# A change to a kernel

A Trainium2 kernel in raw Bass. Each change is traced through the code before it is run; then its result is given, and at the end why.

## The inputs

From the reference program:

~~~python
kernel_name = 'mk_gnn_resnorm_d4_gnn_r8_887f20'
~~~

The reference program's inputs, by name, type and shape:

~~~text
x: float32 [1250, 1024]
src: int32 [21250]
dst: int32 [21250]
L0_gnn_qmask: float32 [50, 60, 2]
L0_gnn_W1: float32 [1024, 512]
L0_gnn_b1: float32 [512]
L0_gnn_gate_w: float32 [4, 1024, 1]
L0_gnn_gate_b: float32 [4, 1]
L1_gnn_W_self0: float32 [1024, 1024]
L1_gnn_W_neigh0: float32 [1024, 1024]
L1_gnn_b0: float32 [1024]
L1_gnn_W_self1: float32 [1024, 1024]
L1_gnn_W_neigh1: float32 [1024, 1024]
L1_gnn_b1: float32 [1024]
L2_gnn_W: float32 [1024, 1024]
L2_gnn_a: float32 [1, 2048]
L3_gnn_W: float32 [1024, 1024]
L3_gnn_b: float32 [1024]
~~~

## The kernel

This version passes the check below. Parts that the changes do not touch are left out, as marked.

~~~python
import numpy as np
import concourse.bass as bass
from concourse import mybir
from contextlib import ExitStack
from dataclasses import dataclass
from itertools import accumulate
N, D, E = 1250, 1024, 21250
T = 125
NT = N // T
NC = E // T
HW = 512
PER = E // N
REACH = 18
RING = 8
BATCH = 10
HEAD = 4
HINT = 30
PAIRS = (T + 1) // 2
ZERO = NT * REACH
WHOLE = 12582912.0
NSLOT = 8
PARTS = ((0, HW // 2), (HW // 2, HW))
CUTS = ((0, 42), (42, 84), (84, 125))
BLOCK = [(T * b + u, T * b + w) for b in range(NT) for u, w in CUTS]
NB = len(BLOCK)
KEYS = 42 * NT
WIN = [(round((T * c + T // 2) / PER) - REACH, round((T * c + T // 2) / PER) + REACH) for c in range(NC)]
SPAN = [[b for b in range(NB) if BLOCK[b][0] <= hi and lo < BLOCK[b][1]] for lo, hi in WIN]
C_FIRST = [min(c for c in range(NC) if b in SPAN[c]) for b in range(NB)]
C_LAST = [max(c for c in range(NC) if b in SPAN[c]) for b in range(NB)]
X0_AT = [2 * k for k in range(8)]
X_FROM = 16
X_UNITS = 64
X_AT = [X_FROM + u * (NC - X_FROM) // X_UNITS for u in range(X_UNITS)]
X_END = [X_AT[8 * n + 7] for n in range(8)]
@dataclass
class Job:
    kind: str
    d: int = 0
    half: int = 0
    layer: int = 0
    w: int = -1
    second: bool = False
class Waiter:
    def __init__(self, eng):
        self.eng, self.seen = eng, {}
    def wait_ge(self, sem, v):
        if v > self.seen.get(id(sem), 0):
            self.eng.wait_ge(sem, v)
            self.seen[id(sem)] = v
def schedule():
    jobs = [Job("x1", n, w=0) for n in range(NT)]
    for k in range(4):
        jobs += [Job("gate", d, layer=k) for d in range(NT)]
    pairs = [("mean", 0), ("mean", 1), ("self", 0), ("self", 1), ("self", 2), ("self", 3)]
    for n in range(2, 8):
        pairs += [("mean", n), ("self", n + 2)]
# ... lines 58 to 71 left out
JOBS = schedule()
NJ = len(JOBS)
def numbered(*kinds):
    at = [j for j, job in enumerate(JOBS) if job.kind in kinds]
    return at, {j: i for i, j in enumerate(at)}
XJ, XI = numbered("x1", "z", "self")
MJ, MI = numbered("gate", "mean", "att", "kept", "loop")
TJ, TI = numbered("gate", "att", "kept")
AJ, AI = numbered("gate", "mean", "att", "loop")
EJ, EI = numbered("gate", "att")
LAST_X = {}
for _j, _job in enumerate(JOBS):
    if _job.w >= 0:
        LAST_X[_job.w] = _j
FIRST_X = {h: next(j for j, job in enumerate(JOBS) if job.w == h) for h in LAST_X}
NH = len(LAST_X)
def finishes(j):
    job = JOBS[j]
    if job.kind == "gate" and job.layer == 3:
        return 0
    if job.layer == 2 and job.second and job.half == 1:
        return 1
    if job.kind == "kept":
        return 2
    if job.kind == "loop" and job.half == 1:
        return 3
    return None
FJ = [j for j in range(NJ) if finishes(j) is not None]
FI = {j: i for i, j in enumerate(FJ)}
PJ = [j for j, job in enumerate(JOBS) if job.kind in ("gate", "att", "kept", "loop") or job.second]
PI = {j: i for i, j in enumerate(PJ)}
J0 = {k: next(j for j, job in enumerate(JOBS) if job.kind == "gate" and job.layer == k) for k in range(4)}
LAST_GATE = J0[3] + NT - 1
LAST_ORDER = (8, 9) + tuple(range(8))
ESPLIT = {J0[k] + d for k in range(4) for d in range(2)}
MSPLIT = {J0[k] for k in range(4)}
EARLY, REST = 0, 1
def blocks_of(j, part):
    return slice(NT - 2, NT) if part else slice(0, NT - 2)
ECUM = list(accumulate(1 + (j in ESPLIT) for j in EJ))
MCUM = list(accumulate(1 + (j in MSPLIT) for j in MJ))
def e_done(j):
    return ECUM[EI[j]] + (j in ESPLIT and JOBS[j].d == 0)
def e_early(j):
    return ECUM[EI[j]] - 1 - JOBS[j].d
def mul_done(j):
    return ECUM[EI[j]] if j in (J0[0], J0[0] + 1) else e_done(j)
def mul_early(j):
    return ECUM[EI[j]] - 1 if j in (J0[0], J0[0] + 1) else e_early(j)
def m_done(j):
    return MCUM[MI[j]]
def z_generation(job):
    if job.kind == "gate":
        return job.layer
    if job.layer in (1, 2):
        return 4 + 2 * (job.layer - 1) + job.half
    return (8 if job.layer == 3 else 10) + job.half
def z_index(job):
    if job.kind == "x1":
        return job.d
    return NT * z_generation(job) + job.d
LOAD_AT = {}
FIRST_AT = {}
SUM_AT, EXP_AT = {}, {}
for _j, _job in enumerate(JOBS):
    if _j > J0[0]:
        FIRST_AT.setdefault(_j - 2, []).append(_j)
# ... lines 139 to 142 left out
ATT = [_j for _j, _job in enumerate(JOBS) if _job.kind == "att"]
def t_slot(j):
    if JOBS[j].kind == "gate":
        return TI[j] % 2
    return JOBS[j].d % (3 if JOBS[j].kind == "att" else 2)
T_BEFORE = {j: next((i for i in reversed(TJ[:TI[j]]) if t_slot(i) == t_slot(j)), None) for j in TJ}
def staging(g):
    if g < 8:
        return g if g < 6 else g + 2
    if g < 16:
        return (0, 1, 6, 7, 2, 3, 4, 5)[g - 8]
    if g < 72:
        return g % 8 if g % 8 < 6 else g % 8 + 4
    return g % 8 % 6 if g < 80 else g % 2
STAGE_AT, SLAB_AT = {}, {}
LAST_SLABS = set()
SPLIT_AHEAD = {LAST_X[8] + 1, LAST_X[8] + 2}
# ... lines 160 to 176 left out
def banks():
    idle, had, held, bank, before = list(range(6)), [None] * 6, {}, {}, {}
    for j, job in enumerate(JOBS):
        if job.kind == "x1":
            b = 4 + j % 2
# ... lines 182 to 196 left out
BANK, BEFORE = banks()
LAST_BANKS = (BANK[NJ - 1], BANK[NJ - 3])
PARTNER = {}
for _j, _job in enumerate(JOBS):
    if _job.second:
        PARTNER[_j] = next(i for i, o in enumerate(JOBS) if o.kind in ("mean", "self") and o.kind != _job.kind
                           and (o.d, o.half, o.layer) == (_job.d, _job.half, _job.layer))
W2_AT = {}
for _j, _job in enumerate(JOBS):
    if _job.layer == 1 and _job.half == 0 and (_job.kind == "self" or (_job.kind == "z" and _job.d > 3)):
        W2_AT[_j] = len(W2_AT)
def r_uses():
    of, by, n = {}, {}, 0
    for j, job in enumerate(JOBS):
        many = (0, 2, 1, 1)[job.layer] if job.kind == "gate" else \
            1 if (job.layer == 2 and job.second) or job.kind in ("att", "kept", "loop") or j in W2_AT else 0
        of[j] = list(range(n, n + many))
        for i in of[j]:
            by[i] = j
        n += many
    return of, by
R_OF, R_BY = r_uses()
ROWS = {7: range(4, 8), 9: range(8, 10)}
def at_group(b, n):
    return 3 * b + n + (b == NT - 1)
ROW_GROUP = 3 * (NT - 1)
def tail_groups():
    of, all_ = {}, [6 + i % 2 for i in range(3 * NT + 1)]
    amid = {}
    for j, job in enumerate(JOBS):
        f = finishes(j)
        if j and finishes(j - 1) == 1:
# ... lines 229 to 250 left out
GROUPS, GROUP_BANK, AMID = tail_groups()
def tail_turn(j):
    return j + 3 + (finishes(j) == 1 and JOBS[j].d >= NT - 2)
TAIL_AT = {}
for _j in range(NT - 3, NJ):
    TAIL_AT.setdefault(tail_turn(_j), []).append(_j)
AMID_AT = {tail_turn(j) + 1: j for j in AMID}
TAIL_FIRST = {j for j in FJ if finishes(j) == 1 or finishes(j) == 0 and j + 3 < LAST_GATE}
def same_bank_before(i):
    return next((k for k in range(i - 1, -1, -1) if GROUP_BANK[k] == GROUP_BANK[i]), None)
STORES = [j for j in range(NJ) if any(w not in ("row", "rows", "wc") for _, w, _ in GROUPS[j])]
WC_GROUPS = [i for j in range(NJ) for i, w, _ in GROUPS[j] if w == "wc"]
STORE = {j: i for i, j in enumerate(STORES)}
def gnn_program(nc, xT, x, es, ed, W1, b1, gw, gb, Ws0, Wn0, b0, Ws1, Wn1, bb1, W2, a2, W3, b3, out):
    f32, fr, bf, f16 = mybir.dt.float32, mybir.dt.float32r, mybir.dt.bfloat16, mybir.dt.float16
    i16, i32 = mybir.dt.int16, mybir.dt.int32
    ALU, ACT = mybir.AluOpType, mybir.ActivationFunctionType
    AXX = mybir.AxisListType.X
    FMAX = 3.0e38
    def dram(name, shape, dt):
        return nc.dram_tensor(name, shape, dt, kind="Internal").ap()
# ... lines 272 to 279 left out
    WHALF = [W1]
# ... lines 281 to 287 left out
    with ctx:
        def sb(name, shape, dt, c=None):
            return (c or ctx).enter_context(nc.sbuf_tensor(name, shape, dt))
        def sem(name):
            return ctx.enter_context(nc.semaphore(name))
        te, ve, ac, po, sy = nc.tensor, nc.vector, nc.scalar, nc.gpsimd, nc.sync
        wh = [sb(f"wh{i}", [128, HW], fr) for i in range(NSLOT)]
        wl = [sb(f"wl{i}", [128, HW], fr) for i in range(NSLOT)]
# ... lines 296 to 298 left out
        XL = [sb(f"xl{i}", [128, 2 * HW], fr) for i in range(2)]
# ... lines 300 to 303 left out
        DEG = sb("DEG", [T, NT], f32)
        DEG3 = sb("DEG3", [T, NT, 3], f32)
        DD, DR, DT = (sb(f"DD{i}", [T, 2, NT], f32) for i in range(3))
        DIS, D3 = DR[:, 0, :], DR[:, 1, :]
        DEGI = sb("DEGI", [T, NT], f32)
        sm = sb("sm", [128, 16], f32)
        flags = sb("flags", [1, 2], i32)
        WC = sb("WC", [128, 2, 8], f32)
        WP = sb("WP", [128, 2, 2, 8], f32)
        GB = sb("GB", [128, 4], f32)
        PQ = [[sb(f"P{i}", [T, NT], f32), sb(f"Q{i}", [T, NT], f32)] for i in range(2)]
        RS = sb("RS", [T, NT], f32)
# ... lines 316 to 318 left out
        bank = [ctx.enter_context(nc.psum_tensor(f"bank{i}", [128, HW], f32)) for i in range(8)]
        Zh = sb("Zh", [T, NT, HW], fr)
        Zl = sb("Zl", [T, NT, HW], fr)
        GF = sb("G", [128, NT, HW], f32)
        G = GF[0:T, :, :]
        GW = sb("GW", [128, 2, D], f32)
        B = sb("B", [128, HW], f32)
        GSF = sb("GSF", [128, D], bf)
# ... lines 327 to 329 left out
        TF = [sb(f"Tt{i}", [128, NT * T], f32) for i in range(2)]
# ... lines 331 to 333 left out
        PB = sb("PB", [T, NT, T], f32)
        ca = ExitStack()
        ei = sb("ei", [T, 2, NC], i32, ca)
        mid, off, hi, lo, key, kb = (sb(n, [T, NC], f32, ca) for n in ("mid", "off", "hi", "lo", "key", "kb"))
        lo16 = sb("lo16", [T, NC, 2], f16, ca)
        iot = sb("iot", [T, KEYS], f16, ca)
        oK = [sb(f"oK{i}", [T, KEYS], bf, ca) for i in range(RING)]
        oL = [sb(f"oL{i}", [T, BATCH, T + 1], bf, ca) for i in range(2)]
        zz = sb("zz", [128, HW], bf, ca)
        Af = [sb(f"Af{i}", [T, NT, T], f32, ca) for i in range(2)]
        AF16 = [sb(f"A16{i}", [128, NT, T], i16, ca) for i in range(2)]
        AT16 = [sb(f"AT16{i}", [128, NT, T], i16, ca) for i in range(2)]
        A16 = [t[0:T, :, :] for t in AF16]
        ca.close()
        Mh += [sb(f"Mh{i}", [T, NT, T], fr) for i in (1, 2)]
        Ml += [sb(f"Ml{i}", [T, NT, T], fr) for i in (1, 2)]
        RF = [sb(f"R{i}", [128, HW], f32) for i in range(4)]
        UF = [sb(f"U{i}", [128, HW], f32) for i in range(2)]
        R, U = [r[0:T, :] for r in RF], [u[0:T, :] for u in UF]
        XB = sb("XO", [128, 2 * D], f32)
        XF = [XB[:, i * D:(i + 1) * D] for i in range(2)]
        XO = [t[0:T, :] for t in XF]
        T3 = [TF[0][:], TF[1][:], XB[:, 0:NT * T]]
        Tt.append(XB[0:T, 0:NT * T].rearrange("p (a c) -> p a c", c=T))
        XT = [sb(f"XT{i}", [128, 8, T], f32) for i in range(2)]
        ZA = [(Zh[:, n, :], Zl[:, n, :]) for n in range(NT)]
        ZB = [(wh[n][0:T, :], wl[n][0:T, :]) for n in range(NSLOT)] + [(t[0:T, 0:HW], t[0:T, HW:2 * HW]) for t in XL]
        STG = [ws[0][:], ws[1][:]] + [TF[i // 2][:, (i % 2) * HW:(i % 2) * HW + HW] for i in range(4)] + [u[:] for u in UF] + \
# ... lines 362 to 377 left out
        d_or = [sem(f"d_or{i}") for i in range(2)]
        s_pad, s_p, s_zz = sem("s_pad"), sem("s_p"), sem("s_zz")
        s_pool0, s_flag, s_a16, s_ok, s_ol, s_ch, s_ev = (sem(n) for n in (
            "s_pool0", "s_flag", "s_a16", "s_ok", "s_ol", "s_ch", "s_ev"))
# ... lines 382 to 396 left out
        def chain(e, ins):
            own[e] += 1
            ins.then_inc(s_own[e], 1)
        def t_release(q, j):
            if j is None:
                return
            q.wait_ge(s_ml, m_done(j))
            if JOBS[j].kind == "att":
                q.wait_ge(s_half, JOBS[j].d + 1)
                m_stored(q, j)
        def m_stored(q, j):
            d = JOBS[j].d
            q.wait_ge(d_m[d % 3], 16 * (d // 3 + 1))
# ... lines 410 to 424 left out
        def r_landed(q, i):
            q.wait_ge(d_r[i % 4], 16 * (i // 4 + 1))
        def build_over(q):
            q.wait_ge(s_ch, NC)
            q.wait_ge(s_te, 3 * NT + 1)
            q.wait_ge(s_a16, NT)
            for i in range(2):
                q.wait_ge(d_a[i], 16 * (NT // 2))
                q.wait_ge(d_at[i], 16 * (NT // 2))
        def row_group(k, d):
            if k:
                return GROUPS[J0[k - 1] + d][0][0]
            return ROW_GROUP if d < 4 else GROUPS[next(j for j in ROWS if d in ROWS[j])][0][0]
        def z_tile(z):
            g, n = divmod(z, NT)
            return (ZB if g in (1, 3) else ZA)[n]
        def stored(q, j):
            i = STORE[j]
            q.wait_ge(d_xt[i % 2], 16 * (i // 2 + 1))
        def x_stored(q, j):
            i = FI[j]
            q.wait_ge(d_xo[i % 2], 16 * (i // 2 + 1))
        def bank_free(q, j):
            o = BEFORE[j]
            if o is None:
                return
            if JOBS[o].kind == "x1":
                q.wait_ge(s_g, JOBS[o].d + 1)
            elif JOBS[o].kind == "z":
                q.wait_ge(s_zl, z_index(JOBS[o]) + 1)
            else:
                q.wait_ge(s_post, PI[o] + 1)
        def slab_split(q, g):
            q.wait_ge(s_wl, g + 1)
# ... lines 459 to 473 left out
        def stage_count(g):
            return sum(staging(i) == staging(g) for i in range(g + 1))
        def fin_of(layer, d):
            return next(j for j in FJ if finishes(j) == layer and JOBS[j].d == d)
        def h_of(f, d):
            return next(j for j, job in enumerate(JOBS) if job.layer == 1 and job.second and (job.half, job.d) == (f, d))
        def u_free(q, j):
            prev = [o for o in PJ if o < j and (JOBS[o].kind in ("att", "kept", "loop") or JOBS[o].second)]
            if len(prev) < 2:
                for g in range(8, 16):
                    if staging(g) > 5:
                        slab_split(q, g)
            for o in prev[-2:]:
                if JOBS[o].layer == 1 and (o != prev[-1] or JOBS[j].layer != 1):
                    q.wait_ge(s_tt, GROUPS[o][-1][0] + 1)
                q.wait_ge(s_post, PI[o] + 1)
        def sync_program(_):
            q = Waiter(sy)
            def stage(g):
                h, k = divmod(g, 8)
                stage_free(q, g)
                sy.dma_start(STG[staging(g)], WHALF[h][k * 128:(k + 1) * 128, :]).then_inc(d_stage[staging(g)], 16)
            def load_bias(src, last):
                if last is not None:
                    q.wait_ge(s_post, PI[last] + 1)
                sy.dma_start(B[:], src.rearrange("(o c) -> o c", o=1).partition_broadcast(128)
                             .rearrange("p o c -> p (o c)")).then_inc(d_b, 16)
            def load_gate(k):
                if k == 1:
                    for g in range(6, 8):
                        slab_split(q, g)
                if k >= 2:
                    q.wait_ge(s_zl, NT)
                    if k == 3:
                        q.wait_ge(s_post, PI[J0[1]])
                sy.dma_start(GW[:, k % 2, :], gw[k].rearrange("c o -> o c").partition_broadcast(128)
                             .rearrange("p o c -> p (o c)")).then_inc(d_gw[k % 2], 16)
            def load_r(i, src):
                r_release(q, i - 4)
                sy.dma_start(RF[i % 4][:], src).then_inc(d_r[i % 4], 16)
            def load(j):
                job = JOBS[j]
                if job.kind in ("x1", "z", "self"):
# ... lines 517 to 520 left out
                    if job.layer in (1, 3, 4):
                        L = {1: 1, 3: 2, 4: 3}[job.layer]
# ... lines 523 to 559 left out
            def store_left(d):
                q.wait_ge(s_pu, d + 1)
                q.wait_ge(d_ul[d % 2], 16 * (d // 2))
                sy.dma_start(ul_d[d], UF[d % 2][:]).then_inc(d_ul[d % 2], 16)
            def late(j):
# ... lines 565 to 594 left out
                elif R_OF[j]:
                    L = {2: 0, 3: 1, 4: 2}[job.layer]
                    x_stored(q, fin_of(L, d))
                    load_r(R_OF[j][0], x_d[L][d][:, f * HW:(f + 1) * HW])
            def result(j):
                if finishes(j) != 3:
                    return
                d, r = JOBS[j].d, R[R_OF[j][0] % 4]
                q.wait_ge(s_xr, d + 1)
                o = out[d * T:(d + 1) * T, HW:D]
                sy.dma_start(o[0:120, :], r[0:120, :]).then_inc(d_or[0], 16)
                sy.dma_start(o[120:T, :], r[120:T, :]).then_inc(d_or[1], 16)
            def store_x1(d):
                q.wait_ge(s_g, d + 1)
                q.wait_ge(d_yl[d % 2], 16 * (d // 2))
                sy.dma_start(yl_d[d], GF[:, d, :]).then_inc(d_yl[d % 2], 16)
            def store_counts(b):
                q.wait_ge(s_a16, b + 1)
                q.wait_ge(d_a[b % 2], 16 * (b // 2))
                sy.dma_start(a_d[b].rearrange("p (a c) -> p a c", c=T), AF16[b % 2][:]).then_inc(d_a[b % 2], 16)
                q.wait_ge(s_te, at_group(b, 2) + 1)
                q.wait_ge(d_at[b % 2], 16 * (b // 2))
                sy.dma_start(at_d[b].rearrange("p (a c) -> p a c", c=T), AT16[b % 2][:]).then_inc(d_at[b % 2], 16)
            sy.dma_start(ei[:, 0, :], es).then_inc(d_edge, 16)
            load(0)
# ... lines 620 to 653 left out
        def tensor_program(_):
# ... lines 655 to 673 left out
            def x0_upper(k):
                q.wait_ge(s_xh, 1)
                q.wait_ge(s_wh, k + 1)
                te.matmul(bank[BANK[0]][0:T, :], xh[0][:, k, :], wh[k][:], start=(k == 0), stop=False)
            def x_product(j):
                for k in range(8):
                    x_part(j, k)
                    if k == 4:
                        attention_row(j)
            def attention_row(j):
                if j not in AMID_AT:
                    return
                o = AMID_AT[j]
                i, b = AMID[o]
                d = JOBS[o].d
                q.wait_ge(s_te, same_bank_before(i) + 1)
                q.wait_ge(s_pq, d + 1)
                te.transpose(bank[b][0:T, 0:T], PQ[0][1][:, d:d + 1].to_broadcast([T, T]), ident[0:T, 0:T]) \
                    .then_inc(s_tt, 1)
            def at_part(b, n):
                i = at_group(b, n)
                u, w = COLS3[n]
                q.wait_ge(s_ev, 3 * b + 3)
                if i >= 2:
                    q.wait_ge(s_te, i - 1)
                for k in range(u, w):
                    m = te.transpose(bank[6 + i % 2][0:T, (k - u) * T:(k - u + 1) * T], Af[b % 2][:, k, :],
                                     ident[0:T, 0:T])
                m.then_inc(s_tt, 1)
            def rows(i, b, which):
                q.wait_ge(s_q, which.stop)
                for n, d in enumerate(which):
                    m = te.transpose(bank[b][0:T, n * T:(n + 1) * T], PQ[0][0][:, d:d + 1].to_broadcast([T, T]),
                                     ident[0:T, 0:T])
                m.then_inc(s_tt, 1)
            def first_rows():
                q.wait_ge(s_p, 4)
                q.wait_ge(s_te, ROW_GROUP - 1)
                rows(ROW_GROUP, 6 + ROW_GROUP % 2, range(0, 4))
            def zeroed(b, stop):
                w = NT * (BLOCK[b][1] - BLOCK[b][0])
                if b >= 4 and not stop:
                    q.wait_ge(s_ev, b - 3)
                return te.matmul(bank[b % 4][0:T, 0:w], zz[0:T, 0:T], zz[0:T, 0:w], start=not stop, stop=stop)
            def chunk(c):
                lo_, hi_ = WIN[c]
                q.wait_ge(s_ol, c // BATCH + 1)
                q.wait_ge(s_ok, c + 1)
                for b in SPAN[c]:
                    if c == C_FIRST[b] and b >= 4:
                        q.wait_ge(s_ev, b - 3)
                    u, w = max(lo_, BLOCK[b][0]), min(hi_ + 1, BLOCK[b][1])
                    m = te.matmul(bank[b % 4][0:T, NT * (u - BLOCK[b][0]):NT * (w - BLOCK[b][0])],
                                  oL[c // BATCH % 2][:, c % BATCH, 0:T], oK[c % RING][:, NT * (u - lo_):NT * (w - lo_)],
                                  start=(c == C_FIRST[b]), stop=(c == C_LAST[b]), skip_group_check=True)
                m.then_inc(s_ch, 1)
            def build():
# ... lines 731 to 738 left out
                with nc.body("pe_chunks", valid_engines=[te.engine]):
                    for c in range(NC):
                        if c == NC - HINT:
                            hint = te.mark_branch_hint_location()
                        chunk(c)
                        if c in X0_AT:
                            x0_upper(X0_AT.index(c))
                        for u in range(X_UNITS):
                            if X_AT[u] == c:
                                x_part(u // 8, u % 8, u >= 8)
                        for b in range(NT - 1):
# ... lines 750 to 756 left out
                with nc.body("pe_general", valid_engines=[te.engine]):
                    te.sem_inc(gP, 1)
                    for t in range(NT):
                        for b in range(3 * t, 3 * t + 3):
                            zeroed(b, False)
                            w = NT * (BLOCK[b][1] - BLOCK[b][0])
                            with te.Fori(0, NC) as c:
                                te.wait_ge(gS, 2)
                                te.sem_clear(gS)
# ... lines 766 to 784 left out
            def m_product(j):
# ... lines 786 to 790 left out
                order = LAST_ORDER if j == LAST_GATE else range(NT)
                for n, s in enumerate(order):
                    part = m_done(j) - (j in MSPLIT and s < blocks_of(j, EARLY).stop)
                    zh, zl = z_tile(z + s)
# ... lines 795 to 814 left out
            def last_product():
# ... lines 816 to 822 left out
                q.wait_ge(s_zl, z + NT)
                for n, (u, w) in enumerate(PARTS):
                    o = bank[LAST_BANKS[n]][0:T, u:w]
                    for s in range(NT):
# ... lines 827 to 834 left out
            def row_sums(j):
                d = JOBS[j].d
                q.wait_ge(s_half, d + 1)
                if d >= 2:
                    q.wait_ge(s_rs, d - 1)
                q.wait_ge(s_te, 3 * NT + 1 + len(AMID) + sum(1 for o in range(j) for _ in GROUPS[o]))
                for c in range(2):
                    m = te.matmul(bank[6 + d % 2][0:T, 0:1], GW[0:T, d % 2, c * T:(c + 1) * T], ones[0:T, 0:1],
                                  start=(c == 0), stop=(c == 1))
                m.then_inc(s_row, 1)
# ... lines 845 to 906 left out
        def scalar_program(_):
            q = Waiter(ac)
            def slab(g):
                h = g // 8
                q.wait_ge(d_stage[staging(g)], 16 * stage_count(g))
                if h == 1 and g % NSLOT < NSLOT - 1:
                    q.wait_ge(s_ms, LAST_ORDER.index(g % NSLOT) + 1)
                elif h:
                    q.wait_ge(s_mm, (LAST_GATE if h == 1 else LAST_X[h - 1]) + 1)
                ac.copy(wh[g % NSLOT][:], STG[staging(g)]).then_inc(s_wh, 1)
# ... lines 917 to 941 left out
            def first_part(j, part):
                blocks = blocks_of(j, part)
                if MI[j] >= 3:
                    q.wait_ge(s_mm, MJ[MI[j] - 3] + 1)
                q.wait_ge(s_mul, mul_done(j) if part else mul_early(j))
                ac.copy(Mh[MI[j] % 3][:, blocks, :], Tt[t_slot(j)][:, blocks, :]).then_inc(s_mh, 1)
            def tanh(j, blocks):
                job, t = JOBS[j], Tt[t_slot(j)]
                k, d = job.layer, job.d
                q.wait_ge(s_te, row_group(k, d) + 1)
                t_release(q, T_BEFORE[j])
                q.wait_ge(s_pad, 6)
                for s in range(blocks.start, blocks.stop):
                    q.wait_ge(s_q, NT * k + s + 1)
                    m = ac.activation(t[:, s, :], PB[:, d, :], ACT.Tanh, bias=PQ[k % 2][1][:, s:s + 1])
                m.then_inc(s_tanh, 1)
            def edge(j):
                job = JOBS[j]
                if job.kind == "gate":
                    tanh(j, blocks_of(j, EARLY) if j in ESPLIT else slice(0, NT))
# ... lines 962 to 977 left out
            def exps(j):
                q.wait_ge(s_leak, JOBS[j].d + 1)
                ac.activation(Tt[t_slot(j)], Tt[t_slot(j)], ACT.Exp, scale=-1.0).then_inc(s_exp, 1)
            def z_upper(i, n, src, scale):
                if scale is None:
                    ac.copy(z_tile(i)[0], src).then_inc(s_zh, 1)
                else:
                    ac.activation(z_tile(i)[0], src, ACT.Copy, scale=scale[:, n:n + 1]).then_inc(s_zh, 1)
            def post(j):
                job = JOBS[j]
                d = job.d
                if job.kind == "x1":
                    z_first(d)
                elif job.kind == "z":
                    q.wait_ge(s_mm, j + 1)
# ... lines 993 to 1007 left out
            def apply(j):
# ... lines 1009 to 1017 left out
                q.wait_ge(s_rstd, i + 1)
                q.wait_ge(s_pad, 8)
                if i in (NT, NT + 1):
                    slab_split(q, 71)
# ... lines 1022 to 1035 left out
            def result(j):
                if finishes(j) != 3:
                    return
                d = JOBS[j].d
                q.wait_ge(s_rstd, FI[j] + 1)
                ac.activation(G[:, d, :], G[:, d, :], ACT.Identity, bias=mv[:, d, 5:6], scale=mv[:, d, 3:4]) \
                    .then_inc(s_xo, 1)
                q.wait_ge(s_xo, FI[j] + 1)
                o = out[d * T:(d + 1) * T, 0:HW]
                ac.dma_start(o[0:120, :], G[0:120, d, :]).then_inc(d_ol[0], 16)
                ac.dma_start(o[120:T, :], G[120:T, d, :]).then_inc(d_ol[1], 16)
# ... lines 1047 to 1078 left out
            def attention_row(j):
                if j not in AMID_AT:
                    return
                i, b = AMID[AMID_AT[j]]
                q.wait_ge(s_tt, i + 1)
                ac.copy(PB[:, JOBS[AMID_AT[j]].d, :], bank[b][0:T, 0:T]).then_inc(s_te, 1)
            def z_first(d):
                q.wait_ge(s_g, d + 1)
                q.wait_ge(s_deg, 2 if d < 5 else 4)
                z_upper(d, d, G[:, d, :], DIS)
            def rows(b, which):
                n = len(which)
                q.wait_ge(d_gb, 16)
                ac.activation(PB[:, which.start:which.stop, :], bank[b][0:T, 0:n * T].rearrange("p (a c) -> p a c", c=T),
                              ACT.Identity, bias=GB[0:T, 0:1]).then_inc(s_te, 1)
            def counts(t):
                for n, (u, w) in enumerate(CUTS):
                    b = 3 * t + n
                    q.wait_ge(s_ch, C_LAST[b] + 1)
                    if t >= 2 and n == 0:
                        q.wait_ge(s_tt, at_group(t - 2, 2) + 1)
                        q.wait_ge(s_a16, t - 1)
                    ac.activation(Af[t % 2][:, :, u:w], bank[b % 4][0:T, 0:NT * (w - u)].rearrange("p (i s) -> p s i", s=NT),
                                  ACT.Copy).then_inc(s_ev, 1)
                if t < NT - 1:
                    counts_whole(t)
            def counts_whole(t):
                q.wait_ge(s_ev, 3 * t + 3)
                if t >= 2:
                    q.wait_ge(d_a[t % 2], 16 * (t // 2))
                q.wait_ge(s_pad, 2)
                ac.copy(A16[t % 2], Af[t % 2][:]).then_inc(s_a16, 1)
            def counts_turned(t):
                for n, (u, w) in enumerate(COLS3):
                    i = at_group(t, n)
                    q.wait_ge(s_tt, i + 1)
                    if t >= 2 and n == 0:
                        q.wait_ge(d_at[t % 2], 16 * (t // 2))
                    q.wait_ge(s_pad, 4)
                    ac.activation(AT16[t % 2][0:T, u:w, :], bank[6 + i % 2][0:T, 0:(w - u) * T]
                                  .rearrange("p (a c) -> p a c", c=T), ACT.Copy, accum_out=DEG3[:, t, n:n + 1]).then_inc(s_te, 1)
            ac.dma_start(ei[:, 1, :], ed).then_inc(d_edge, 16)
            q.wait_ge(s_zz, 1)
            for n in range(NT):
                ac.copy(GF[96:128, n, :], zz[96:128, :]).then_inc(s_zz, 1)
            first(0)
            for g in range(8):
                slab(g)
            first(1)
            for t in range(NT):
                if t > 4:
                    first(t)
                counts(t)
                if 1 <= t < 4:
                    first(t + 1)
                counts_turned(t)
                if t == 1:
                    q.wait_ge(s_pad, 4)
                    slab_split(q, 5)
                    for i in range(2):
                        ac.copy(TF[i][96:128, :], zz[96:128, 0:1].to_broadcast([32, NT * T])).then_inc(s_pad, 1)
                if t == 7:
                    for d in range(3):
                        z_first(d)
                if t == 8:
                    for d in range(3, 5):
                        z_first(d)
                    q.wait_ge(s_tt, ROW_GROUP + 1)
                    rows(6 + ROW_GROUP % 2, range(0, 4))
            tanh(J0[0], blocks_of(J0[0], EARLY))
            counts_whole(NT - 1)
            first_part(J0[0], EARLY)
            tanh(J0[0] + 1, blocks_of(J0[0] + 1, EARLY))
            for d in range(5, NT - 1):
                z_first(d)
            build_over(q)
            for j in range(NT - 1, NJ + 3):
                attention_row(j)
                for i in TAIL_AT.get(j, []):
                    if i in TAIL_FIRST:
                        tail(i)
                for i in FIRST_AT.get(j, []):
                    if i in MSPLIT:
                        first_part(i, EARLY)
                    elif i not in ESPLIT:
                        first(i)
                if j in EXP_AT:
                    exps(EXP_AT[j])
# ... lines 1167 to 1196 left out
        def vector_program(_):
            q = Waiter(ve)
            big = {}
            def mine():
                q.wait_ge(s_own["v"], own["v"])
            def slab(g):
                q.wait_ge(s_wh, g + 1)
                ve.tensor_tensor(wl[g % NSLOT][:], STG[staging(g)], wh[g % NSLOT][:].bitcast(f32), ALU.subtract) \
                    .then_inc(s_wl, 1)
            def second(j):
                job = JOBS[j]
                if job.kind in ("x1", "z", "self"):
                    i = XI[j]
                    q.wait_ge(s_xh, i + 1)
                    if 2 <= i < NT:
                        q.wait_ge(s_mm, i - 1)
                    if NT <= i < NT + 2:
                        q.wait_ge(s_ms, LAST_ORDER.index(8 + i % 2) + 1)
                    ve.tensor_tensor(xl[i % 2][:], xs[i % 2][:], xh[i % 2][:].bitcast(f32), ALU.subtract).then_inc(s_xl, 1)
                    return
                i = MI[j]
                q.wait_ge(s_mh, m_done(j))
                if job.kind in ("mean", "loop"):
                    M = Ar[AI[j] % 2]
                    with ve.If(big["v"] > 0):
                        ve.tensor_tensor(Ml[i % 3][:], M[:], Mh[i % 3][:].bitcast(f32), ALU.subtract).then_inc(s_ml, 1)
                    with ve.Else():
                        ve.sem_inc(s_ml, 1)
                else:
                    M = Tt[t_slot(j)]
                    ve.tensor_tensor(Ml[i % 3][:], M[:], Mh[i % 3][:].bitcast(f32), ALU.subtract).then_inc(s_ml, 1)
            def second_part(j, part):
                i, blocks = MI[j], blocks_of(j, part)
                q.wait_ge(s_mh, m_done(j) - (part == EARLY))
                ve.tensor_tensor(Ml[i % 3][:, blocks, :], Tt[t_slot(j)][:, blocks, :],
                                 Mh[i % 3][:, blocks, :].bitcast(f32), ALU.subtract).then_inc(s_ml, 1)
            def times(j, part=None):
                blocks = slice(0, NT) if part is None else blocks_of(j, part)
                job, t, a = JOBS[j], Tt[t_slot(j)], AI[j]
                q.wait_ge(d_ar[a % 2], 16 * (a // 2 + 1))
                if job.kind == "gate":
                    q.wait_ge(s_tanh, e_early(j) if part == EARLY else e_done(j))
                    ve.tensor_tensor(t[:, blocks, :], t[:, blocks, :], Ar[a % 2][:, blocks, :], ALU.mult).then_inc(s_mul, 1)
                else:
                    q.wait_ge(s_exp, job.d + 1)
                    ve.scalar_tensor_tensor(t, t, FMAX, Ar[a % 2][:], ALU.min, ALU.mult).then_inc(s_mul, 1)
            def edge(j):
                job = JOBS[j]
                if job.kind == "gate":
                    times(j, EARLY if j in ESPLIT else None)
                elif job.kind == "loop":
                    a = AI[j]
                    q.wait_ge(d_ar[a % 2], 16 * (a // 2 + 1))
                    ve.tensor_tensor(Ar[a % 2][:, job.d, :], Ar[a % 2][:, job.d, :], ident[0:T, 0:T], ALU.add) \
                        .then_inc(s_diag, 1)
            def leak(j):
                t = Tt[t_slot(j)]
                q.wait_ge(s_sum, JOBS[j].d + 1)
                ve.scalar_tensor_tensor(t, t, 0.1, t, ALU.mult, ALU.max).then_inc(s_leak, 1)
            def row_scale(j):
                d = JOBS[j].d
                q.wait_ge(s_row, 2 + d + 1)
                chain("v", ve.tensor_scalar(RS[:, d:d + 1], bank[6 + d % 2][0:T, 0:1], 1e-5, None, ALU.add))
                mine()
                ve.reciprocal(RS[:, d:d + 1], RS[:, d:d + 1]).then_inc(s_rs, 1)
            def lower(j):
                for i in FIRST_AT.get(j, []):
                    if i in MSPLIT:
                        second_part(i, EARLY)
                    elif JOBS[i].kind in ("gate", "att", "kept"):
                        second(i)
            def z_lower(i, n, src, scale):
                zh, zl = z_tile(i)
                q.wait_ge(s_zh, i + 1)
                if scale is None:
                    ve.tensor_tensor(zl, src, zh.bitcast(f32), ALU.subtract).then_inc(s_zl, 1)
                else:
                    ve.scalar_tensor_tensor(zl, src, scale[:, n:n + 1], zh.bitcast(f32), ALU.mult,
                                            ALU.subtract).then_inc(s_zl, 1)
            def gates(i, src, slot, last):
                n = i % NT
                mine()
                if i:
                    q.wait_ge(s_q, i)
                ve.tensor_tensor_reduce(out=GS[:, 0:HW], in0=src, in1=GW[0:T, slot, HW:D], scale=1.0, scalar=0.0,
                                        op0=ALU.mult, op1=ALU.add, accum_out=PQ[slot][1][:, n:n + 1]).then_inc(s_q, 1)
                q.wait_ge(s_q, i + 1)
                ins = ve.tensor_tensor_reduce(out=GS[:, 0:HW], in0=src, in1=GW[0:T, slot, 0:HW], scale=1.0, scalar=0.0,
                                              op0=ALU.mult, op1=ALU.add, accum_out=PQ[slot][0][:, n:n + 1])
                ins.then_inc(last, 1)
            def stats_left(j, left):
                i, d = FI[j], JOBS[j].d
                if i >= NT:
                    q.wait_ge(s_rstd, i - NT + 1)
                mine()
                chain("v", ve.bn_stats(st[:, d, 0:6], left))
            def stats(j, right):
                i, d = FI[j], JOBS[j].d
                m = mv[:, d, :]
                if i >= NT:
                    q.wait_ge(s_xo, i - NT + 1)
                mine()
                chain("v", ve.bn_stats(st[:, d, 6:12], right))
                mine()
                chain("v", ve.bn_aggr(m[:, 0:2], st[:, d, :]))
                mine()
                ve.tensor_scalar(m[:, 2:3], m[:, 1:2], 1e-5, None, ALU.add).then_inc(s_post, 1)
            def apply_right(j):
                d, r = JOBS[j].d, R[R_OF[j][0] % 4]
                q.wait_ge(s_rstd, FI[j] + 1)
                ve.tensor_scalar(r, r, mv[:, d, 3:4], mv[:, d, 5:6], ALU.mult, ALU.add).then_inc(s_xr, 1)
            def last_post():
# ... lines 1309 to 1312 left out
                r_landed(q, r)
                for n, (a, b) in enumerate(PARTS):
                    p = bank[LAST_BANKS[n]][0:T, :]
                    q.wait_ge(s_part, n + 1)
# ... lines 1317 to 1351 left out
            def post(j):
# ... lines 1353 to 1419 left out
                elif job.kind == "loop":
# ... lines 1421 to 1434 left out
                    if f == 0:
# ... lines 1436 to 1439 left out
                        else:
                            for n, (a, b) in enumerate(PARTS):
                                chain("v", ve.bn_stats(st4[:, n, :], G[:, d, a:b]))
                    else:
# ... lines 1444 to 1463 left out
                    ve.tensor_tensor(WC[:], WP[:, 0, :, :], WP[:, 1, :, :], ALU.add).then_inc(s_wc, 1)
            def x1_post(d):
                q.wait_ge(s_mm, d + 1)
                q.wait_ge(d_b, 16)
                q.wait_ge(d_gw[0], 16)
                q.wait_ge(s_zz, 1 + NT)
                if d:
                    q.wait_ge(s_p, d)
                ve.tensor_tensor(G[:, d, :], bank[BANK[d]][0:T, :], B[0:T, :], ALU.add).then_inc(s_g, 1)
                q.wait_ge(s_g, d + 1)
                gates(d, G[:, d, :], 0, s_p)
            def large():
                mine()
                chain("v", ve.reduce_max(sm[0:T, 2:3], DEG[:], AXX))
                mine()
                ve.tensor_scalar(sm[0:T, 3:4], sm[0:T, 2:3], 4096.0, None, ALU.is_gt).then_inc(s_flag, 1)
            def large_known():
                q.wait_ge(s_row, 2)
                ve.tensor_copy(flags[0:1, 1:2], bank[5][0:1, 0:1]).then_inc(s_flag, 1)
                q.wait_ge(s_flag, 4)
                big["v"] = ve.value_load(flags[0:1, 1:2], min_val=0, max_val=T)
            def prologue():
                ve.memset(zz[:], 0.0).then_inc(s_zz, 1)
                for t in AF16 + AT16:
                    ve.memset(t[96:128, :, :], 0.0).then_inc(s_pad, 1)
                q.wait_ge(s_pool0, 1)
                chain("v", ve.tensor_scalar(mid[:], iot[:, ZERO:ZERO + NC], float(T) / PER, float(T // 2) / PER, ALU.mult,
                                            ALU.add))
                mine()
                chain("v", ve.tensor_scalar(mid[:], mid[:], WHOLE, -WHOLE, ALU.add, ALU.add))
                mine()
                q.wait_ge(d_edge, 32)
                chain("v", ve.tensor_tensor(off[:], ei[:, 1, :], mid[:], ALU.subtract))
                mine()
                chain("v", ve.tensor_tensor_reduce(out=key[:], in0=off[:], in1=off[:], scale=1.0, scalar=0.0, op0=ALU.mult,
                                                   op1=ALU.max, accum_out=sm[0:T, 0:1]))
                mine()
                ve.tensor_scalar(sm[0:T, 1:2], sm[0:T, 0:1], REACH * REACH + 0.5, None, ALU.is_gt).then_inc(s_flag, 1)
                chain("v", ve.tensor_scalar(hi[:], ei[:, 0, :], 1.0 / T, -62.0 / T, ALU.mult, ALU.add))
                mine()
                chain("v", ve.tensor_scalar(hi[:], hi[:], WHOLE, -WHOLE, ALU.add, ALU.add))
                mine()
                q.wait_ge(s_row, 1)
                ve.tensor_copy(flags[0:1, 0:1], bank[7][0:1, 0:1]).then_inc(s_flag, 1)
                chain("v", ve.scalar_tensor_tensor(lo16[:], hi[:].unsqueeze(2).to_broadcast([T, NC, 2]), -float(T),
                                                   ei[:, 0, :].unsqueeze(2).to_broadcast([T, NC, 2]), ALU.mult, ALU.add))
                chain("v", ve.scalar_tensor_tensor(kb[:], off[:], float(NT), hi[:], ALU.mult, ALU.add))
                mine()
                low_part(0)
                for c in range(HEAD):
                    key_part(c)
            def low_part(i):
                if i >= 2:
                    q.wait_ge(s_ch, BATCH * (i - 1))
                ve.tensor_tensor(oL[i % 2][:].rearrange("p c (l k) -> p c l k", k=2),
                                 lo16[:, BATCH * i:BATCH * (i + 1), :].unsqueeze(2).to_broadcast([T, BATCH, PAIRS, 2]),
                                 iot[:, ZERO:ZERO + 2 * PAIRS].rearrange("p (l k) -> p l k", k=2).unsqueeze(1)
                                 .to_broadcast([T, BATCH, PAIRS, 2]), ALU.is_equal).then_inc(s_ol, 1)
            def key_part(c):
                if c >= RING:
                    q.wait_ge(s_ch, c - RING + 1)
                n = NT * (WIN[c][1] + 1 - WIN[c][0])
                ve.tensor_scalar(oK[c % RING][:, 0:n], iot[:, 0:n], kb[:, c:c + 1], None, ALU.is_equal).then_inc(s_ok, 1)
            def build():
                q.wait_ge(s_flag, 2)
                v = ve.value_load(flags[0:1, 0:1], min_val=0, max_val=T)
                before, mark = dict(q.seen), dict(own)
                with ve.If(v < 1):
                    for c in range(HEAD, NC):
                        if c % BATCH == 0:
                            low_part(c // BATCH)
                        key_part(c)
                        for g in range(8):
                            if c == X_AT[g] - 6:
                                slab(g)
                        for n in range(NT - 1):
                            if c == X_AT[8 * n] - 8 if n < 8 else c == NC - 8:
                                second(n)
                        for n in range(7):
                            if c == X_END[n] + RING:
                                x1_post(n)
                        if c == C_LAST[14] + 12:
                            degrees(0, 5)
                        if c in (150, 155, 160):
                            d = (150, 155, 160).index(c)
                            z_lower(d, d, G[:, d, :], DIS)
                after, q.seen = q.seen, before
                own.update(mark)
                with ve.Else():
                    q.wait_ge(s_ol, 1)
                    q.wait_ge(s_ok, HEAD)
                    ve.scalar_tensor_tensor(lo[:], hi[:], -float(T), ei[:, 0, :], ALU.mult, ALU.add).then_inc(s_whole, 1)
                    ve.scalar_tensor_tensor(key[:], ei[:, 1, :], float(NT), hi[:], ALU.mult, ALU.add).then_inc(s_whole, 1)
                    ve.wait_ge(s_whole, 2)
                    for g in range(8):
                        slab(g)
                    second(0)
                    for t in range(NT):
                        for b in range(3 * t, 3 * t + 3):
                            w = NT * (BLOCK[b][1] - BLOCK[b][0])
                            with ve.Fori(0, NC) as c:
                                ve.wait_ge(gP, 1)
                                ve.sem_clear(gP)
                                ve.tensor_scalar(oL[0][:, 0, 0:T], iot[:, ZERO:ZERO + T], lo[:, bass.ds(c, 1)], None,
                                                 ALU.is_equal).then_inc(gS, 1)
                                ve.tensor_scalar(oK[0][:, 0:w], iot[:, 0:w], float(NT * BLOCK[b][0] + ZERO), key[:, bass.ds(c, 1)],
                                                 ALU.add, ALU.is_equal).then_inc(gS, 1)
                        if t < 8:
                            second(t + 1)
                        if t < 7:
                            x1_post(t)
                        if t == 5:
                            degrees(0, 5)
                        if t == 8:
                            for d in range(3):
                                z_lower(d, d, G[:, d, :], DIS)
                q.seen = {k: min(n, after.get(k, 0)) for k, n in q.seen.items()}
                x1_post(7)
                second(NT - 1)
                for d in range(3, 5):
                    z_lower(d, d, G[:, d, :], DIS)
                degrees(5, NT)
                times(J0[0], EARLY)
                x1_post(8)
                second_part(J0[0], EARLY)
                large()
                for d in range(5, NT - 1):
                    z_lower(d, d, G[:, d, :], DIS)
                x1_post(NT - 1)
            def degrees(u, w):
                q.wait_ge(s_te, at_group(w - 1, 2) + 1)
                chain("v", ve.reduce_sum(DEG[:, u:w], DEG3[:, u:w, :], AXX))
                mine()
                chain("v", ve.tensor_scalar(DD[:, 0, u:w], DEG[:, u:w], 1.0, None, ALU.max))
                chain("v", ve.tensor_scalar(DD[:, 1, u:w], DEG[:, u:w], 1.0, None, ALU.add))
                mine()
                ve.reciprocal(DEGI[:, u:w], DD[:, 0, u:w]).then_inc(s_deg, 1)
# ... lines 1601 to 1658 left out
        def gpsimd_program(_):
            q = Waiter(po)
            def mine():
                q.wait_ge(s_own["p"], own["p"])
            def rsqrt(o, v, tmp, exponent):
                chain("p", po.tensor_tensor(o, v, exponent, ALU.pow))
                mine()
                chain("p", po.tensor_tensor(tmp, o, o, ALU.mult))
                mine()
                chain("p", po.tensor_tensor(tmp, tmp, v, ALU.mult))
                mine()
                chain("p", po.tensor_scalar(tmp, tmp, -0.5, 1.5, ALU.mult, ALU.add))
                mine()
                return po.tensor_tensor(o, o, tmp, ALU.mult)
            def ahead(j):
                job = JOBS[j]
# ... lines 1675 to 1679 left out
                if job.layer == 1:
                    r_landed(q, r[1])
                    if d >= 2:
                        q.wait_ge(d_ul[d % 2], 16 * (d // 2))
                    po.tensor_tensor(UF[d % 2][:], RF[r[0] % 4][:], RF[r[1] % 4][:], ALU.add).then_inc(s_pu, 1)
                else:
                    q.wait_ge(s_zl, 3 * NT + d + 1)
                    q.wait_ge(s_post, PI[j] + 1)
                    po.tensor_tensor(G[:, d, :], R[r[0] % 4], G[:, d, :], ALU.add).then_inc(s_pu, 1)
            def second(j):
                job = JOBS[j]
                if job.kind != "att":
                    return
                d, t = job.d, Tt[t_slot(j)]
                s = GW[0:T, d % 2, 0:5 * T].rearrange("p (a c) -> p a c", c=T)
                q.wait_ge(s_mul, mul_done(j))
                if d >= 2:
                    q.wait_ge(s_row, 2 + d - 1)
                chain("p", po.tensor_tensor(s, t[:, 0:5, :], t[:, 5:10, :], ALU.add))
                mine()
                chain("p", po.tensor_tensor(s[:, 0:2, :], s[:, 0:2, :], s[:, 2:4, :], ALU.add))
                mine()
                po.tensor_tensor(s[:, 0, :], s[:, 0, :], s[:, 4, :], ALU.add).then_inc(s_half, 1)
            def soon(j):
                if finishes(j) is None:
                    return
                i = FI[j]
                m = mv[:, JOBS[j].d, :]
                if i >= NT:
                    q.wait_ge(s_xo, i - NT + 1)
                q.wait_ge(s_post, PI[j] + 1)
                if j == NJ - 1:
                    po.tensor_tensor(m[:, 3:4], m[:, 2:3], half[0:T, 0:1], ALU.pow).then_inc(s_root, 1)
                    return
                chain("p", rsqrt(m[:, 3:4], m[:, 2:3], m[:, 4:5], half[0:T, 0:1]))
                mine()
                po.tensor_scalar(m[:, 5:6], m[:, 0:1], m[:, 3:4], -1.0, ALU.mult, ALU.mult).then_inc(s_rstd, 1)
            def rsqrt_degrees(u, w, n):
                q.wait_ge(s_deg, n)
                rsqrt(DR[:, :, u:w], DD[:, :, u:w], DT[:, :, u:w], half[0:T, :].rearrange("p (a c) -> p a c", a=2)[:, :, u:w]) \
                    .then_inc(s_deg, 1)
            po.iota(iot[:], [[1, KEYS]], base=-ZERO, channel_multiplier=0, allow_small_or_imprecise_dtypes=True) \
                .then_inc(s_pool0, 1)
            chain("p", po.memset(ident[:], 0.0))
            mine()
            po.affine_select(out=ident[:], in_=ident[:], compare_op=ALU.not_equal, fill=1.0, base=0,
                             pattern=[[-1, 128]], channel_multiplier=1).then_inc(s_pool0, 1)
            po.memset(ones[:], 1.0).then_inc(s_pool0, 1)
            chain("p", po.memset(half[:], -0.5))
            mine()
            rsqrt_degrees(0, 5, 1)
            rsqrt_degrees(5, NT, 3)
            for j in range(NT - 1, NJ + 3):
                for i in FIRST_AT.get(j, []):
                    second(i)
                if j == J0[0]:
                    build_over(q)
                    q.wait_ge(s_deg, 4)
                    for i, t in enumerate(XF):
                        po.memset(t[96:128, :], 0.0).then_inc(s_pad, 1)
                        q.wait_ge(s_pad, 7 + i)
                if j < NJ:
                    ahead(j)
                    soon(j)
        block = ctx.enter_context(nc.Block())
        block.tensor(tensor_program)
        block.vector(vector_program)
        block.scalar(scalar_program)
        block.gpsimd(gpsimd_program)
        block.sync(sync_program)
_OUTS = [((N, D), "float32")]
def kernel(**inputs):
    import numpy as _np
    import concourse.bacc as _bacc
# ... lines 1754 to 1758 left out
    arrays = {
        "xT": x.reshape(NT, T, 8, 128).transpose(0, 3, 2, 1).reshape(NT, 128, 8 * T),
        "x": _np.pad(x, ((0, 3), (0, 0))),
        "es": get["src"].reshape(NC, T).T,
        "ed": get["dst"].reshape(NC, T).T,
        "W1": get["L0_gnn_W1"], "b1": get["L0_gnn_b1"], "gw": get["L0_gnn_gate_w"], "gb": get["L0_gnn_gate_b"],
        "Ws0": get["L1_gnn_W_self0"], "Wn0": get["L1_gnn_W_neigh0"], "b0": get["L1_gnn_b0"],
# ... lines 1766 to 1769 left out
    for name, a in arrays.items():
        a = _np.ascontiguousarray(a)
        named[f"in_{name}"] = a
        args.append(nc.dram_tensor(f"in_{name}", a.shape, _mybir.dt.from_np(a.dtype), kind="ExternalInput").ap())
    o = nc.dram_tensor("out_0", _OUTS[0][0], _mybir.dt.float32, kind="ExternalOutput").ap()
# ... lines 1775 to 1778 left out
~~~

## The check

Each version is built for the chip and then run in the instruction-level simulator with its race detector on. The run must end, and the outputs must be finite and agree with the reference within bounds. A version can fail by a data race, a semaphore race, a deadlock, NaN or inf, wrong values, a read of memory that it has not written, or a refusal by the build. The simulator fills memory that was never written with NaN and refuses most reads of bytes that still belong to an earlier tile.

## Change 1, to the kernel above

~~~diff
--- before.py
+++ after.py
@@ -31,7 +31,8 @@
 X0_AT = [2 * k for k in range(8)]
 X_FROM = 16
 X_UNITS = 64
-X_AT = [X_FROM + u * (NC - X_FROM) // X_UNITS for u in range(X_UNITS)]
+X_AT = [X_FROM + (u - u % (2 if u < 8 else 4)) * (NC - X_FROM) // X_UNITS for u in range(X_UNITS)]
+Z_AT = (134, 137, 155)
 X_END = [X_AT[8 * n + 7] for n in range(8)]
 @dataclass
 class Job:
@@ -1137,9 +1138,11 @@
                     slab_split(q, 5)
                     for i in range(2):
                         ac.copy(TF[i][96:128, :], zz[96:128, 0:1].to_broadcast([32, NT * T])).then_inc(s_pad, 1)
-                if t == 7:
-                    for d in range(3):
+                if t == 5:
+                    for d in range(2):
                         z_first(d)
+                if t == 6:
+                    z_first(2)
                 if t == 8:
                     for d in range(3, 5):
                         z_first(d)
@@ -1484,8 +1487,6 @@
                 big["v"] = ve.value_load(flags[0:1, 1:2], min_val=0, max_val=T)
             def prologue():
                 ve.memset(zz[:], 0.0).then_inc(s_zz, 1)
-                for t in AF16 + AT16:
-                    ve.memset(t[96:128, :, :], 0.0).then_inc(s_pad, 1)
                 q.wait_ge(s_pool0, 1)
                 chain("v", ve.tensor_scalar(mid[:], iot[:, ZERO:ZERO + NC], float(T) / PER, float(T // 2) / PER, ALU.mult,
                                             ALU.add))
@@ -1544,8 +1545,8 @@
                                 x1_post(n)
                         if c == C_LAST[14] + 12:
                             degrees(0, 5)
-                        if c in (150, 155, 160):
-                            d = (150, 155, 160).index(c)
+                        if c in Z_AT:
+                            d = Z_AT.index(c)
                             z_lower(d, d, G[:, d, :], DIS)
                 after, q.seen = q.seen, before
                 own.update(mark)
@@ -1568,12 +1569,12 @@
                                                  ALU.is_equal).then_inc(gS, 1)
                                 ve.tensor_scalar(oK[0][:, 0:w], iot[:, 0:w], float(NT * BLOCK[b][0] + ZERO), key[:, bass.ds(c, 1)],
                                                  ALU.add, ALU.is_equal).then_inc(gS, 1)
+                        if t == 5:
+                            degrees(0, 5)
                         if t < 8:
                             second(t + 1)
                         if t < 7:
                             x1_post(t)
-                        if t == 5:
-                            degrees(0, 5)
                         if t == 8:
                             for d in range(3):
                                 z_lower(d, d, G[:, d, :], DIS)
@@ -1727,6 +1728,9 @@
             po.memset(ones[:], 1.0).then_inc(s_pool0, 1)
             chain("p", po.memset(half[:], -0.5))
             mine()
+            for i, t in enumerate(AF16 + AT16):
+                po.memset(t[96:128, :, :].rearrange("p a c -> p (a c)").bitcast(bf), 0.0).then_inc(s_pad, 1)
+                q.wait_ge(s_pad, i + 1)
             rsqrt_degrees(0, 5, 1)
             rsqrt_degrees(5, NT, 3)
             for j in range(NT - 1, NJ + 3):
~~~

### Trace

1. The diff, hunk by hunk.
 - `X_AT`: the first 8 units share a chunk in pairs, later units in fours. It drives `x_part`, `slab`, `second`, and through `X_END` also `x1_post`. New `Z_AT = (134, 137, 155)`.
 - Scalar: `z_first(0)`, `z_first(1)` move to `t == 5` and `z_first(2)` to `t == 6` (from `t == 7`). Touches `Zh`, `s_zh`, `s_g`, `s_deg`.
 - Vector prologue: four pad memsets of `AF16`, `AT16` (`s_pad`) are removed.
 - Vector `If` branch: `z_lower(0..2)` move from 150, 155, 160 to `Z_AT`.
 - Vector `Else` branch: `degrees(0, 5)` moves ahead of `second(t + 1)` at `t == 5`.
 - Gpsimd: the four pad memsets appear here, through a `bf` view, each followed by a wait on `s_pad`.

2. `X_AT` by hand, with NC = 170 and step 154/64. Units 0-7 sit at 16, 16, 20, 20, 25, 25, 30, 30. The fours start at 35, 44, 54, 64, 73, 83, 93, 102, 112, 121, 131, 141, 150, 160. So `X_END` = 30, 44, 64, 83, 102, 121, 141, 160. Every `X_AT[8n]` is unchanged, because 8n is a multiple of 4. No unit is lost: the largest is 160 < 170, and the loop over `u` keeps k ascending inside one chunk.

3. Are the slabs ready for product 0? `slab(g)` runs at vector c = 10, 10, 14, 14, 19, 19, 24, 24, all at or above HEAD = 4, so all eight are met. They wait on `s_wh` g + 1. The scalar queue issues slabs 0-7 before `counts(0)`, and for h = 0 the only printed wait is `d_stage`, so no chunk is needed. `second(0)` is at c = 8. PE uses units 0, 1 at chunk 16 and units 6, 7 at chunk 30, both later. This closes; the body of `x_part` is left out.

4. `second(n)` is at 8, 27, 46, 65, 85, 104, 123, 142, and 162 for n = 8. For n >= 2 it waits `s_mm >= n - 1`, the end of product n - 2: `second(2)` at 46 against 30, `second(5)` at 104 against 83, `second(8)` at 162 against 141. PE passes those chunks on keys already issued, so no wait reaches forward.

5. `x1_post(n)` at `X_END[n] + RING`: 38, 52, 72, 91, 110, 129, 149. At c = 38 `key_part` already needs `s_ch >= 31`, and units 6, 7 follow chunk 30 on the in-order PE queue, so `s_mm` arrives without further keys. Bank reuse (4 + n % 2): product 2 starts at 54 and needs `s_g` 1 from c = 38; product 5 starts at 112 and needs `s_g` 4 from c = 91; product 7 starts at 150 and needs `s_g` 6 from c = 129. Each post precedes the chunk that needs it. Could grouping break the PSUM accumulation? The products run one after another, neighbouring ones in different banks of 4 and 5, counts use 0-3 and turned blocks 6-7, so no other group's clear reaches the open one.

6. Do the moved `z_first` calls wait on something unreachable? `C_LAST[3t + 2]` is 17(t + 1) + 1: 86 for t = 4, 103 for t = 5, 120 for t = 6. `z_first(0)` needs `s_g` 1 and `s_deg` 2. `degrees(0, 5)` is at vector c = 86 + 12 = 98 and needs `s_te` 15, given by `counts_turned(4)`. Scalar reaches `z_first(0)` after `counts(5)`, which needs chunk 103, so vector has already passed 98. The gpsimd `rsqrt_degrees(0, 5, 1)` then needs only `s_deg` 1. `z_first(1)` needs the post at 52, `z_first(2)` the post at 72. No cycle.

7. Do the earlier `z_lower` calls wait on a future key? The chunk of `at_part(5)` is left out. But `second(6)` at c = 123 already waits for `first(6)`, which follows `counts_turned(5)` on scalar. So that turn is reachable by 123, and `z_first(0)`, `z_first(1)` sit just before `first(6)`. Vector 134 and 137 are later. In the same way `second(7)` at 142 needs `first(7)`, after `counts_turned(6)` and `z_first(2)`; the third `z_lower` is at 155. The z order on both engines stays 0, 1, 2, 3, 4, so `s_zh >= i + 1` names the right tile. `Zh`, `Zl` lie outside `ca`, and G is only read.

8. Can `s_deg >= 2` be met by the wrong increment? The third one, vector's `degrees(5, NT)`, comes after `z_lower(0)`, which waits `s_zh` 1, itself behind `s_deg` 2. The order still holds in both branches.

9. The `Else` branch. At t = 5 `second(6)` needs `first(6)`, now behind `z_first(0)` and so behind `s_deg` 2. Does the old place of `degrees` make a cycle? It would, but the diff puts `degrees(0, 5)` first. Does that one block? It needs `s_te` 15, and `second(5)` at t = 4 already waited for `first(5)`, after `counts_turned(4)`. At t = 6 `second(7)` needs `z_first(2)`, whose `s_g` 3 came at t = 2. Branch totals of `own["v"]` are equal, since both still contain one `degrees(0, 5)`.

10. The pads. Gpsimd writes partitions 96-127 of SBUF tensors, which it may. The view is 1250 adjacent 2-byte elements, and bf16 zero is all zero bits. `AF16` takes counts 1, 2 and `AT16` 3, 4; `counts_whole` waits 2 and `counts_turned` waits 4 before rewriting partitions 96-124. So the stores find rows 125-127 written. The memsets depend on nothing but gpsimd's own earlier work.

11. Can scalar's two `TF` increments be mistaken? They follow `q.wait_ge(s_pad, 4)`, so gpsimd's waits 1-4 are met by its own. Later pads 7, 8 follow `build_over`, with `s_a16` at NT, past scalar's t = 1. New owners of that memory also pass `build_over`, whose `s_te`, `d_a`, `d_at` counts follow the pads. Vector printed no read of `s_pad`, so removing its memsets drops no wait.

12. Weighing. No fault was met. The riskiest new access is `z_first(0)` at t = 5, which could have locked scalar against vector; `degrees` at c = 98, and its move before `second(6)` in the `Else`, close it. The remaining doubt is the left-out `build`, `first` and `x_part`. The forecast is a pass.

Verdict before the run: it passes the check (chance of passing: 90 in 100).

### Result

The version passed the check. It also gave the right result on a Trainium2 chip.

## Why change 1 passed

A near version failed with a data race:

~~~text
RaceCondition: Serialization hazard (Pool instruction with Q7 core 6 writing SBUF partitions 96-111 then Pool instruction with Q7 core 0 writing SBUF partitions 96-111): the earlier instruction is Pool instruction #10 and engine Pool is only synchronized with Pool instructions through #7 when the current instruction issues; two Q7 cores both reading, or both writing, the same 16 SBUF partitions at the same time can corrupt data and hang the Pool engine (seen on trn2 hardware). Make the Pool engine wait for the earlier instruction's completion before it issues the current one.
Earlier instruction:
[cut]
~~~

From that version to this one:

~~~diff
--- before.py
+++ after.py
@@ -1570,10 +1570,10 @@
                                 ve.tensor_scalar(oK[0][:, 0:w], iot[:, 0:w], float(NT * BLOCK[b][0] + ZERO), key[:, bass.ds(c, 1)],
                                                  ALU.add, ALU.is_equal).then_inc(gS, 1)
+                        if t == 5:
+                            degrees(0, 5)
                         if t < 8:
                             second(t + 1)
                         if t < 7:
                             x1_post(t)
-                        if t == 5:
-                            degrees(0, 5)
                         if t == 8:
                             for d in range(3):
@@ -1728,7 +1728,8 @@
             po.memset(ones[:], 1.0).then_inc(s_pool0, 1)
             chain("p", po.memset(half[:], -0.5))
-            for t in AF16 + AT16:
+            mine()
+            for i, t in enumerate(AF16 + AT16):
                 po.memset(t[96:128, :, :].rearrange("p a c -> p (a c)").bitcast(bf), 0.0).then_inc(s_pad, 1)
-            mine()
+                q.wait_ge(s_pad, i + 1)
             rsqrt_degrees(0, 5, 1)
             rsqrt_degrees(5, NT, 3)
~~~

The easiest place to break is the block of pad memsets now on gpsimd. In a Pool compute instruction the Q7 cores are counted from the operand's start partition. `po.memset(half[:], -0.5)` likely starts at 0, so core 6 writes 96-111. `po.memset(t[96:128, ...` starts at 96, so core 0 writes 96-111. The Trainium skill's GPSIMD page adds that a core starts the next Pool instruction while other cores may still be writing.

The `mine()` directly after the `half` memset keeps this right: Pool waits for that memset before the first pad. The near version had that `mine()` only after the loop. Its message fits: instruction #10, core 6 writing 96-111, then core 0 writing 96-111, with Pool synchronized only through #7. Likely #10 is the `half` memset; the message as printed does not name the pair.

The opposite change of mapping comes after the last pad, where `rsqrt_degrees` likely works from partition 0. Here `q.wait_ge(s_pad, i + 1)` reaches 4 first. The near version's `mine()` there counted `s_own`, which the pads do not increment, so it did not cover them; no printed message reports that second pair. Between pads the mapping is the same, so those waits do not answer this message.

The trace in hindsight. The forecast was right. Steps 6 and 7 decided the scalar and vector side, and recount correctly: `C_LAST` is 86, 103, 120 for t = 4, 5, 6, and `degrees(0, 5)` sits at c = 98.

Step 10 left the main risk unexamined. It checked the view, the counts and who reads the pads, but never which Q7 cores write 96-111 before and after; `mine()` was not weighed.

Steps 3, 7 and 9 leaned on the left-out `build`, `first` and `x_part`; the pass settles these for the branch that ran. The `Else` order in step 9 is supported by the code; no output printed shows that branch run.

To carry over. When memsets starting at partition 96 move onto Pool, check that a completion wait or an explicit drain separates them from the neighbouring Pool instructions starting at partition 0, before and after, and that a semaphore wait used for this proves the earlier instruction's completion.
